# A change to a kernel

A Trainium2 kernel in Tile for eight cores. Each change is traced through the code before it is run; then its result is given, and at the end why.

## The inputs

From the reference program:

~~~python
kernel_name = 'mk_macaron_d1_jaxref_r8_4e8ae1'
~~~

The reference program's inputs, by name, type and shape, before any split over the cores:

~~~text
L0_attn_x: bfloat16 [4, 512, 128]
L0_attn_in_proj_w: bfloat16 [512, 128]
L0_attn_conv_w: bfloat16 [256, 1, 4]
L0_attn_conv_b: bfloat16 [256]
L0_attn_x_proj_w: bfloat16 [40, 256]
L0_attn_dt_proj_w: bfloat16 [256, 8]
L0_attn_dt_proj_b: bfloat16 [256]
L0_attn_A_log: bfloat16 [256, 16]
L0_attn_D: bfloat16 [256]
L0_attn_out_proj_w: bfloat16 [128, 256]
L0_ffn_gate_w: bfloat16 [8, 128]
L0_ffn_w1: bfloat16 [8, 512, 128]
L0_ffn_w2: bfloat16 [8, 128, 512]
L0_ffn_w3: bfloat16 [8, 512, 128]
~~~

## The kernel

This version passes the check below.

~~~python
from itertools import zip_longest
from concourse import mybir
import concourse.bass as bass
F32 = mybir.dt.float32
BF = mybir.dt.bfloat16
I32 = mybir.dt.int32
U32 = mybir.dt.uint32
AF = mybir.ActivationFunctionType
OP = mybir.AluOpType
AX = mybir.AxisListType
ET = mybir.EngineType
ALL8 = [list(range(8))]
def input_shard_spec():
    quarter = ("core_b", "hbm")
    return {
        "L0_attn_x": ("core_a", quarter, None),
        "L0_attn_A_log": (quarter, None),
        "L0_attn_dt_proj_w": (quarter, None),
        "L0_attn_dt_proj_b": (quarter,),
        "L0_attn_D": (quarter,),
    }
def weave(*gens):
    for _ in zip_longest(*gens):
        pass
def run(gen):
    for _ in gen:
        pass
def kernel(tc, ins, outs):
    nc = tc.nc
    ins = {k: v[(slice(None),) * len(v.shape)] for k, v in ins.items()}
    with tc.sbuf_pool(name="w", bufs=1) as wp, tc.sbuf_pool(name="a", bufs=1) as ap, \
            tc.sbuf_pool(name="d", bufs=3) as dp, tc.psum_pool(name="ps", bufs=1) as ps:
        with tc.manual_schedule(engines={ET.PE, ET.Activation, ET.DVE, ET.SP}):
            body(tc, nc, ins, outs, wp, ap, dp, ps)
def body(tc, nc, ins, outs, wp, ap, dp, ps):
    V, S, G, T = nc.vector, nc.scalar, nc.gpsimd, nc.tensor
    def pbank(tag="h", bufs=4, dt=F32, shape=(128, 512)):
        return ps.tile(list(shape), dt, name="ps_" + tag, tag=tag, bufs=bufs)
    def mbank(dt=F32, shape=(128, 512)):
        return pbank(tag="m", bufs=1, dt=dt, shape=shape)
    def ybank(shape=(128, 512)):
        return pbank(tag="y", bufs=1, shape=shape)
    def abank(shape=(128, 512)):
        return pbank(tag="acc", bufs=2, shape=shape)
    def abank_bf(shape):
        return pbank(tag="acc", bufs=2, dt=BF, shape=shape)
    x_bf = ap.tile([128, 2, 128], BF, name="x_bf")
    gw = wp.tile([8, 128], BF, name="gw")
    w1T = wp.tile([128, 1, 4096], BF, name="w1T")
    w3T = wp.tile([128, 1, 4096], BF, name="w3T")
    w2T = wp.tile([128, 4, 1024], BF, name="w2T")
    w1f = ins["L0_ffn_w1"].rearrange("e f h -> (e f) h")
    w3f = ins["L0_ffn_w3"].rearrange("e f h -> (e f) h")
    w2f = ins["L0_ffn_w2"].rearrange("e h f -> (e h) f")
    alog = wp.tile([64, 16], BF, name="alog")
    ipn = wp.tile([128, 4, 128], BF, name="ipn")
    opn = wp.tile([128, 256], BF, name="opn")
    xpn = wp.tile([40, 256], BF, name="xpn")
    dtw = wp.tile([64, 8], BF, name="dtw")
    cw = wp.tile([128, 2, 4], BF, name="cw")
    vec = wp.tile([128, 2], BF, name="vec")
    vq = wp.tile([64, 2], BF, name="vq")
    def ld1(dst, src, a, b):
        nc.sync.dma_start_transpose(out=dst[:, :, a * 512:b * 512], in_=src[a * 512:b * 512])
    def ld2(a, b):
        nc.sync.dma_start_transpose(out=w2T[:, :, a * 128:b * 128], in_=w2f[a * 128:b * 128])
    nc.sync.dma_start(out=x_bf[:], in_=ins["L0_attn_x"].rearrange("b p c -> p b c"))
    nc.scalar.dma_start(out=gw[:], in_=ins["L0_ffn_gate_w"])
    S.preload_act_table_set("natural_log_exp_and_others")
    def loads():
        for d_, s_ in ((alog[:], ins["L0_attn_A_log"]), (ipn[:], ins["L0_attn_in_proj_w"].rearrange("(c p) h -> p c h", p=128)),
                       (cw[:], ins["L0_attn_conv_w"].rearrange("(c p) o k -> p c (o k)", p=128)),
                       (dtw[:], ins["L0_attn_dt_proj_w"]),
                       (xpn[:], ins["L0_attn_x_proj_w"]),
                       (opn[:], ins["L0_attn_out_proj_w"]),
                       (vec[:], ins["L0_attn_conv_b"].rearrange("(c p) -> p c", p=128)),
                       (vq[:, 0:1], ins["L0_attn_dt_proj_b"].rearrange("(p o) -> p o", o=1)),
                       (vq[:, 1:2], ins["L0_attn_D"].rearrange("(p o) -> p o", o=1))):
            nc.gpsimd.dma_start(out=d_, in_=s_)
        for a, b in ((0, 2), (2, 5), (5, 8)):
            ld1(w1T, w1f, a, b)
            ld1(w3T, w3f, a, b)
            ld2(a, b)
    hot = wp.tile([128, 512], BF, name="hot")
    V.memset(hot[:], 0.0)
    dt_ = [ap.tile([128, 512], BF, name="dt%d" % j) for j in range(2)]
    dtu = [ap.tile([128, 512], BF, name="dtu%d" % j) for j in range(2)]
    R = wp.tile([128, 8, 8, 16], BF, name="R")
    RA = wp.tile([128, 8, 8, 16], BF, name="RA")
    mhalf = wp.tile([128, 2], F32, name="mhalf")
    V.memset(mhalf[:], -0.5)
    eps_t = wp.tile([128, 1], F32, name="eps_t")
    V.memset(eps_t[:], 1e-5)
    ones = wp.tile([128, 1], BF, name="ones")
    V.memset(ones[:], 1.0)
    onesf = wp.tile([128, 1], F32, name="onesf")
    V.memset(onesf[:], 1.0)
    pid_t = T.partition_id()
    col0 = T.snap((pid_t // 4) * 512)
    pid_v = V.partition_id()
    g4 = V.snap((pid_v // 4) * 4)
    half = V.snap((pid_v // 2) % 2)
    oth = V.snap(1 - half)
    vhs = (half, oth)
    sub = V.snap((pid_v % 2) * 64)
    sbo = V.snap(64 - sub)
    subs = (sub, sbo)
    blocks = [[V.snap(hv * 128 + sv) for sv in subs] for hv in vhs]
    def x_own(j):
        return x_bf[:, j, :]
    idb = wp.tile([128, 128], BF, name="idb")
    idf = wp.tile([128, 128], F32, name="idf")
    G.affine_select(out=idf[:], in_=onesf[:].broadcast_to([128, 128]), compare_op=OP.is_equal, fill=0.0, base=0,
                    pattern=[[-1, 128]], channel_multiplier=1)
    V.tensor_copy(idb[:], idf[:])
    iota8 = wp.tile([128, 8], F32, name="iota8")
    G.iota(iota8[:], pattern=[[1, 8]], base=0, channel_multiplier=0, allow_small_or_imprecise_dtypes=True)
    def warm(src, n, bank=None):
        wpst = (bank or ybank)()
        for _ in range(n):
            T.matmul(wpst[:, 0:src.free_size()], hot[:, 0:128], src, start=True, stop=True)
    loads()
    def g_stats(xt, js, mv):
        st = dp.tile([128, 2, 6], F32, name="st", tag="st")
        for j in js:
            V.bn_stats(st[:, j, :], xt(j))
        yield
        for j in js:
            V.bn_aggr(mv[:, j, :], st[:, j, :])
        yield
    def rstd_pool(mv, r, js):
        jl = slice(js[0], js[-1] + 1)
        v = dp.tile([128, len(js), 1], F32, name="v", tag="v")
        G.tensor_scalar(v[:], mv[:, jl, 1:2], 1e-5, None, OP.add)
        G.tensor_tensor(r[:, jl, :], v[:], mhalf[:, jl].unsqueeze(2), OP.pow)
    def rstd_act(mv, r, js):
        jl = slice(js[0], js[-1] + 1)
        lv = dp.tile([128, len(js), 1], F32, name="lv", tag="lv")
        S.activation(lv[:], mv[:, jl, 1:2], AF.Ln, bias=eps_t[:])
        S.activation(r[:, jl, :], lv[:], AF.Exp, scale=-0.5)
    def apply_ln(out, xt, mv, r, j):
        V.tensor_scalar(out[:, j, :], xt(j), mv[:, j, 0:1], r[:, j, :], OP.subtract, OP.mult)
    class F:
        pass
    def ffn_state():
        f = F()
        f.mv = ap.tile([128, 2, 2], F32, name="mv", tag="mv", bufs=2)
        f.r = ap.tile([128, 2, 1], F32, name="r", tag="r", bufs=2)
        f.xn = ap.tile([128, 2, 128], F32, name="xn", tag="xn", bufs=2)
        f.xnT = ap.tile([128, 2, 128], BF, name="xnT", tag="xnT", bufs=2)
        f.xnTf = ap.tile([128, 2, 128], F32, name="xnTf", tag="xnTf", bufs=2)
        f.wt = ap.tile([128, 2, 8], BF, name="wt", tag="wt", bufs=2)
        return f
    def transp(f, js, gap):
        pt = mbank(shape=(128, 2, 128))
        for j in js:
            T.transpose(pt[:, j, :], f.xn[:, j, :], idf[:])
        for j in js:
            V.tensor_copy(f.xnT[:, j, :], pt[:, j, :])
        jl = slice(js[0], js[-1] + 1)
        V.tensor_copy(f.xnTf[:, jl, :], pt[:, jl, :])
        warm(hot[:, 0:128], gap)
    def g_gate(f, js):
        n = len(js)
        jl = slice(js[0], js[-1] + 1)
        sp = mbank(shape=(128, n, 8))
        for k, j in enumerate(js):
            T.matmul(sp[:, k, :], f.xnTf[:, j, :], gT[:], start=True, stop=True)
        def tl(name, shape, dt=F32):
            return dp.tile([128] + list(shape), dt, name=name, tag="g_" + name, bufs=2)
        s = sp
        yield
        top = tl("top", (n, 8))
        idx = tl("idx", (n, 8), U32)
        for k in range(n):
            V.max(top[:, k, :], s[:, k, :])
        yield
        for k in range(n):
            V.max_index(idx[:, k, :], top[:, k, :], s[:, k, :])
        SH = [128, n, 2, 8]
        tk = top[:, :, 0:2].unsqueeze(3).broadcast_to(SH)
        d = tl("d", (n, 2, 8))
        V.tensor_tensor(d[:], tk, top[:].unsqueeze(2).broadcast_to(SH), OP.subtract)
        yield
        ab = tl("ab", (n, 8))
        V.scalar_tensor_tensor(ab[:], top[:], -1.0, top[:], OP.mult, OP.max)
        th = tl("th", (n, 2, 8))
        S.activation(th[:], d[:], AF.Tanh, scale=0.5)
        yield
        idxf = tl("idxf", (n, 2))
        V.tensor_copy(idxf[:], idx[:, :, 0:2])
        fac = tl("fac", (n, 2, 8))
        V.tensor_tensor(fac[:], tk, ab[:].unsqueeze(2).broadcast_to(SH), OP.max)
        yield
        oh = tl("oh", (n, 2, 8))
        V.tensor_tensor(oh[:], iota8[:].unsqueeze(1).unsqueeze(1).broadcast_to(SH),
                        idxf[:].unsqueeze(3).broadcast_to(SH), OP.is_equal)
        keep = tl("keep", (n, 2, 8))
        V.scalar_tensor_tensor(keep[:], fac[:], 0.02, d[:], OP.mult, OP.is_ge)
        yield
        den = tl("den", (n, 2, 8))
        V.tensor_scalar(den[:], th[:], 1.0, -0.5, OP.add, OP.mult)
        V.memset(keep[:, :, 1, 0:1], 0.0)
        yield
        V.reciprocal(den[:], den[:])
        num = tl("num", (n, 2, 8))
        V.scalar_tensor_tensor(num[:], th[:], 1.0, keep[:], OP.subtract, OP.mult)
        yield
        ee = tl("ee", (n, 2, 8))
        V.tensor_tensor(ee[:], num[:], den[:], OP.mult)
        yield
        ssum = tl("ssum", (n, 2))
        V.tensor_reduce(ssum[:], ee[:], AX.X, OP.add)
        yield
        V.reciprocal(ssum[:], ssum[:])
        yield
        wk = tl("wk", (n, 2, 8))
        V.tensor_tensor(wk[:], oh[:], ssum[:].unsqueeze(3).broadcast_to(SH), OP.mult)
        yield
        V.tensor_tensor(f.wt[:, jl, :], wk[:, :, 0, :], wk[:, :, 1, :], OP.add)
        yield
    def unit_h1(f, e, j):
        h1 = pbank()
        for c in range(4):
            T.matmul(h1[:, c * 128:(c + 1) * 128], w1T[:, 0, e * 512 + c * 128:e * 512 + (c + 1) * 128],
                     f.xnT[:, j, :], start=True, stop=True)
        s1 = ap.tile([128, 512], BF, name="s1", tag="s1", bufs=16)
        S.activation(s1[:], h1[:], AF.Silu)
        return s1
    def unit_h3(e, rhs, s1, mode):
        h3 = pbank()
        for c in range(4):
            T.matmul(h3[:, c * 128:(c + 1) * 128], w3T[:, 0, e * 512 + c * 128:e * 512 + (c + 1) * 128],
                     rhs, start=True, stop=True)
        hh = ap.tile([128, 512], BF, name="hh", tag="hh", bufs=8)
        src = h3
        if mode != "D":
            src = dp.tile([128, 512], BF, name="t3", tag="t3", bufs=4)
            S.copy(src[:], h3[:])
        if mode == "P":
            G.tensor_tensor(hh[:], src[:], s1[:], OP.mult)
            return hh, None
        return hh, lambda: V.tensor_tensor(hh[:], src[:], s1[:], OP.mult)
    def unit_y(e, hh, y, start, stop):
        for c in range(4):
            T.matmul(y, hh[:, c * 128:(c + 1) * 128], w2T[:, c, e * 128:(e + 1) * 128],
                     start=start and c == 0, stop=stop and c == 3)
    idb4 = idb[:].unsqueeze(1).broadcast_to([128, 4, 128])
    vecf = wp.tile([128, 2], F32, name="vecf")
    vqf = wp.tile([64, 2], F32, name="vqf")
    cwo = wp.tile([128, 2, 4], BF, name="cwo")
    wcn = wp.tile([128, 2, 4, 128], BF, name="wcn")
    ipz = wp.tile([128, 1, 128], BF, name="ipz")
    idbr = wp.tile([128, 128], BF, name="idbr")
    xpp = wp.tile([40, 2, 2, 64], BF, name="xpp")
    wc = wp.tile([128, 2, 4, 128], BF, name="wc")
    wz = wp.tile([128, 64], BF, name="wz")
    opT = wp.tile([64, 4, 128], BF, name="opT")
    xpT = wp.tile([128, 2, 32], BF, name="xpT")
    wB = wp.tile([128, 2, 8, 16], BF, name="wB")
    wC = wp.tile([128, 2, 8, 16], BF, name="wC")
    dtwT = wp.tile([8, 64], BF, name="dtwT")
    wdt = wp.tile([128, 2, 64], BF, name="wdt")
    dD = wp.tile([64, 64], BF, name="dD")
    def prep_pool():
        pid_g = G.partition_id()
        hv = G.snap((pid_g // 2) % 2)
        hvs = (hv, G.snap(1 - hv))
        sg = G.snap((pid_g % 2) * 64)
        sgs = (sg, G.snap(64 - sg))
        for c in range(2):
            G.tensor_copy(cwo[:, c:c + 1, :], cw[:, bass.ds(hvs[c], 1), :])
        for a in range(2):
            G.tensor_copy(idbr[:, 64 * a:64 * a + 64], idb[:, bass.ds(sgs[a], 64)])
        for c in range(2):
            G.tensor_tensor(wcn[:, c], ipn[:, bass.ds(hvs[c], 1), :].broadcast_to([128, 4, 128]),
                            cwo[:, c, :].unsqueeze(2).broadcast_to([128, 4, 128]), OP.mult)
        G.tensor_copy(ipz[:], ipn[:, bass.ds(G.snap(hv + 2), 1), :])
        for c in range(2):
            for a in range(2):
                G.tensor_copy(xpp[:, c, a, :], xpn[:, bass.ds(G.snap(hvs[c] * 128 + sgs[a]), 64)])
    def g_prep():
        for c in range(2):
            tp = pbank(shape=(128, 4, 128))
            for k in range(4):
                T.matmul(tp[:, k], wcn[:, c, k, :], idbr[:], start=True, stop=True)
            S.copy(wc[:, c], tp[:])
            yield
    def g_prep_b():
        tz = pbank(shape=(128, 66))
        T.matmul(tz[:, 0:64], ipz[:, 0, :], idbr[:, 0:64], start=True, stop=True)
        T.matmul(tz[:, 64:66], idbr[:], vec[:], start=True, stop=True)
        tp = pbank(dt=BF, shape=(128, 512))
        T.transpose(tp[:8, 0:64], dtw[:], idb[:64, :64])
        for c in range(2):
            T.transpose(tp[:, 64 + c * 40:104 + c * 40], xpp[:, c].rearrange("p a f -> p (a f)"), idb[:40, :40])
        yield
        V.tensor_copy(dtwT[:], tp[:8, 0:64])
        for c in range(2):
            V.tensor_copy(vecf[:, c:c + 1], tz[:, bass.ds(vhs[c] + 64, 1)])
        yield
        V.tensor_copy(wz[:], tz[:, 0:64])
        wps2 = pbank(shape=(128, 2, 64))
        for c in range(2):
            T.matmul(wps2[:, c, :], xpp[0:8, c].rearrange("p a f -> p (a f)"), dtwT[:], start=True, stop=True)
        yield
        V.tensor_copy(xpT[:], tp[:, 64:144].rearrange("p (c f) -> p c f", c=2)[:, :, 8:40])
        V.tensor_copy(vqf[:], vq[:])
        yield
        tq = pbank(dt=BF, shape=(64, 4, 128))
        for r in range(4):
            T.transpose(tq[:, r], opn[:, r * 64:(r + 1) * 64], idb[:])
        V.tensor_copy(wdt[:], wps2[:])
        yield
        S.copy(opT[:], tq[:])
        V.tensor_copy(wB[:], xpT[:, :, 0:16].unsqueeze(2).broadcast_to([128, 2, 8, 16]))
        yield
        V.tensor_copy(wC[:], xpT[:, :, 16:32].unsqueeze(2).broadcast_to([128, 2, 8, 16]))
        V.tensor_scalar(dD[:], idb[:64, :64], vqf[:, 1:2], None, OP.mult)
    f = ffn_state()
    An = wp.tile([64, 16], F32, name="An")
    gT = wp.tile([128, 8], F32, name="gT")
    gps = mbank(dt=BF, shape=(128, 8))
    Ab = wp.tile([64, 16], BF, name="Ab")
    warm(hot[:], 5)
    T.transpose(gps[:], gw[:], idb[:8, :8])
    warm(hot[:], 3)
    for j in range(2):
        run(g_stats(x_own, (j,), f.mv))
        if j:
            V.tensor_copy(gT[:], gps[:])
        rstd_act(f.mv, f.r, (j,))
    S.activation(An[:], alog[:], AF.Exp)
    S.preload_act_table_set("silu_and_others")
    for j in range(2):
        apply_ln(f.xn, x_own, f.mv, f.r, j)
    transp(f, (0, 1), 2)
    V.tensor_scalar(Ab[:], An[:], -1.0, None, OP.mult)
    E0 = wp.tile([128, 120], BF, name="E0")
    ygs = [ap.tile([64, 8, 128], BF, name="ygs%d" % j) for j in range(2)]
    def select(dst, src):
        G.affine_select(out=dst[0:64].rearrange("p i a s -> p (i a) s"), in_=src, compare_op=OP.is_equal, fill=0.0,
                        base=0, pattern=[[-1, 64], [0, 16]], channel_multiplier=1)
    def consts_a():
        select(R, ones[:64].unsqueeze(1).broadcast_to([64, 64, 16]))
    def consts_b():
        select(RA, Ab[:].unsqueeze(1).broadcast_to([64, 64, 16]))
    def consts_c():
        G.affine_select(out=E0[:], in_=ones[:].broadcast_to([128, 120]), compare_op=OP.is_ge, fill=0.0, base=16 * 56,
                        pattern=[[-16, 120]], channel_multiplier=1)
        G.affine_select(out=E0[:], in_=E0[:], compare_op=OP.is_ge, fill=0.0, base=15 - 16 * 56,
                        pattern=[[16, 120]], channel_multiplier=-1)
        for j in range(2):
            G.memset(ygs[j][:], 0.0)
    prep_pool()
    consts_a()
    for t_ in [RA, R] + dt_ + dtu:
        G.memset(t_[64:128], 0.0)
    def g_ffn(f, js, resid, out, order, modes, side_steps, batched, early=0, mid=None, on_done=None, lag=3,
              hold=(), defer=0):
        xs = ap.tile([128, 2, 8, 128], BF, name="xs", tag="xs")
        ready = set()
        st = {"gate": False, "n": 0}
        def g_scale_x(j, q):
            wps = pbank(shape=(128, 4, 128))
            for k in range(4):
                T.matmul(wps[:, k, :], f.wt[:, j, 4 * q + k:4 * q + k + 1].broadcast_to([128, 128]), idb[:],
                         start=True, stop=True)
            V.tensor_tensor(xs[:, j, 4 * q:4 * q + 4, :], wps[:], f.xnT[:, j:j + 1, :].broadcast_to([128, 4, 128]), OP.mult)
            ready.add((j, q))
            yield
        def g_chain():
            for n_, _ in enumerate(g_gate(f, js)):
                if mid is not None and n_ >= 5:
                    next(mid, None)
                yield
            st["gate"] = True
            yield
            for j in js:
                for q in range(2):
                    if (j, q) not in batched:
                        yield from g_scale_x(j, q)
        chain = g_chain()
        sides = [chain]
        s1, tick, todo = {}, 0, []
        ybanks, ycount = {}, {}
        accs, left = {}, {j: sum(4 if (j, q) in batched else 16 for q in range(2)) for j in js}
        full = dict(left)
        outq = []
        def step_side(n):
            for _ in range(0 if hold else n):
                if sides and next(sides[0], "end") == "end":
                    sides.pop(0)
        def acc_mm(j, a, b):
            if j not in accs:
                accs[j] = abank((128, 128))
            T.matmul(accs[j][:], a, b, start=left[j] == full[j], stop=left[j] == 1)
            left[j] -= 1
            if left[j] == 0:
                V.tensor_tensor(out[:, j, :], accs[j][:], resid(j), OP.add)
                outq.append(j)
                if on_done is not None:
                    sides.append(on_done(j, st))
        def do_y(e, j, hh):
            key = (j, e // 4)
            if key not in batched:
                for c in range(4):
                    acc_mm(j, hh[:, c * 128:(c + 1) * 128], w2T[:, c, e * 128:(e + 1) * 128])
                return
            if key not in ybanks:
                ybanks[key] = ybank((128, 4, 128)) if len(ybanks) % 2 == 0 else mbank(shape=(128, 4, 128))
            unit_y(e, hh, ybanks[key][:, e % 4], True, True)
            ycount[key] = ycount.get(key, 0) + 1
            if ycount[key] == 4:
                todo.append((tick + 1, lambda: do_scale(key)))
        def do_scale(key):
            j, q = key
            while not st["gate"]:
                next(chain)
            sc = ap.tile([128, 4, 128], BF, name="sc", tag="sc", bufs=3)
            V.tensor_tensor(sc[:], ybanks[key][:], f.wt[:, j, 4 * q:4 * q + 4].unsqueeze(2).broadcast_to([128, 4, 128]), OP.mult)
            todo.append((tick + 2, lambda: do_acc(j, sc)))
        def do_acc(j, sc):
            for k in range(4):
                acc_mm(j, idb[:], sc[:, k, :])
        def service():
            for it in sorted([i for i in todo if i[0] <= tick], key=lambda i: i[0]):
                todo.remove(it)
                it[1]()
        for kind, unit in order:
            if kind == "h":
                s1[unit] = unit_h1(f, *unit)
                if st["n"] == 0:
                    step_side(early)
                    yield None
                continue
            tick += 1
            if kind == "g":
                e, j = unit
                mode = modes[st["n"]]
                st["n"] += 1
                rhs = f.xnT[:, j, :]
                if (j, e // 4) not in batched:
                    while (j, e // 4) not in ready:
                        next(chain)
                    rhs = xs[:, j, e, :]
                hh, mul = unit_h3(e, rhs, s1[e, j], mode)
                if mul is not None and defer:
                    todo.append((tick + defer, mul))
                elif mul is not None:
                    mul()
                todo.append((tick + (lag + 2 if mode == "P" else lag), lambda e=e, j=j, hh=hh: do_y(e, j, hh)))
            service()
            step_side(side_steps)
            yield None
            while outq:
                yield outq.pop(0)
        while todo:
            tick += 1
            service()
            for g_ in list(sides):
                if next(g_, "end") == "end":
                    sides.remove(g_)
            while outq:
                yield outq.pop(0)
            yield None
        st["n"] = 99
        if mid is not None:
            sides.append(g_prep_b())
        while sides:
            for g_ in list(sides):
                if next(g_, "end") == "end":
                    sides.remove(g_)
    x1 = ap.tile([128, 2, 128], F32, name="x1")
    def ahead(units, look):
        o = [("h", u_) for u_ in units[:look]]
        for n, u_ in enumerate(units):
            if n + look < len(units):
                o.append(("h", units[n + look]))
            o.append(("g", u_))
        return o
    U = [(0, 0), (1, 0), (0, 1), (1, 1), (2, 0), (3, 0), (2, 1), (3, 1), (4, 0), (5, 0), (6, 0), (7, 0),
         (4, 1), (5, 1), (6, 1), (7, 1)]
    order1 = ahead(U[:4], 4)
    for a, b in ((4, 9), (9, 16)):
        order1 += [("h", U[a]), ("h", U[a + 1]), ("w", 0), ("h", U[a + 2]), ("w", 0), ("h", U[a + 3])]
        order1 += ahead(U[a:b], 4)[4:]
    xn2 = ap.tile([128, 2, 128], BF, name="xn2")
    mine = ap.tile([128, 2, 128], BF, name="mine")
    every = ap.tile([128, 2, 8, 128], BF, name="every")
    mv2 = ap.tile([128, 2, 2], F32, name="mv2")
    r2 = ap.tile([128, 2, 1], F32, name="r2")
    def exchange(dst, src, after=None):
        with tc.collective(replica_groups=ALL8, shared_outs=[dst], sems=1) as cc:
            n_ = cc.remote_dma_broadcast_einops(dst, src, remote_sem=cc.sems[0], repeat="R p f -> S p R f")
            cc.wait_inc(cc.sems[0], n_, acquire=[dst])
            if after is not None:
                after()
    def g_ln2(j, st):
        while st["n"] < 16:
            yield
        yield from g_stats(lambda q: x1[:, q, :], (j,), mv2)
        rstd_pool(mv2, r2, (j,))
        yield
        yield
        apply_ln(xn2, lambda q: x1[:, q, :], mv2, r2, j)
        warm(hot[:], 3)
        yield
        pt2 = pbank(dt=BF, shape=(128, 128))
        T.transpose(pt2[:], xn2[:, j, :], idb[:])
        V.tensor_copy(mine[:, j], pt2[:])
        yield
        if j == 1:
            with tc.collective(replica_groups=ALL8, shared_outs=[every[:]], sems=2) as cc:
                ns = [cc.remote_dma_broadcast_einops(every[:, q], mine[:, q, :], remote_sem=cc.sems[q],
                                                     repeat="R p f -> S p R f") for q in range(2)]
                for q in range(2):
                    cc.wait_inc(cc.sems[q], ns[q], acquire=[every[:, q]])
            consts_b()
            consts_c()
        yield
    u = [ap.tile([128, 2, 512], BF, name="u%d" % j) for j in range(2)]
    sz = [ap.tile([64, 512], BF, name="sz%d" % j) for j in range(2)]
    Br = [ap.tile([128, 512], BF, name="Br%d" % j) for j in range(2)]
    Cr = [ap.tile([128, 512], BF, name="Cr%d" % j) for j in range(2)]
    x2 = ap.tile([128, 2, 128], F32, name="x2")
    x3 = ap.tile([128, 2, 128], BF, name="x3")
    yall = [ap.tile([64, 8, 128], BF, name="yall%d" % j) for j in range(2)]
    yo = [ap.tile([64, 4, 128], BF, name="yo%d" % j) for j in range(2)]
    yps = {}
    def conv(J, c):
        up = pbank()
        xj = every[:, J].rearrange("p r t -> p (r t)")
        for k in (3, 2, 1, 0):
            T.matmul(up[:, 3 - k:512], wc[:, c, k, :], xj[:, bass.ds(col0, 509 + k)], start=(k == 3), stop=(k == 0))
        S.activation(u[J][:, c, :], up[:], AF.Silu, bias=vecf[:, c:c + 1])
    def gate_z(J):
        zp = pbank(shape=(64, 512))
        T.matmul(zp[:], wz[:], every[:, J].rearrange("p r t -> p (r t)")[:, bass.ds(col0, 512)], start=True, stop=True)
        S.activation(sz[J][:], zp[:], AF.Silu)
    banks = {}
    def pre_proj(J):
        bk = (pbank(shape=(64, 512)), pbank(), (ybank, mbank)[J](shape=(128, 512)))
        banks[J] = bk
        for c in range(2):
            T.matmul(bk[0][:], wdt[:, c], u[J][:, c, :], start=(c == 0), stop=(c == 1))
        S.activation(dt_[J][0:64], bk[0][:], AF.Softplus, bias=vqf[:, 0:1])
    def proj_bc(J):
        for q, w_ in ((1, wB), (2, wC)):
            for c in range(2):
                T.matmul(banks[J][q][:], w_[:, c].rearrange("p a b -> p (a b)"), u[J][:, c, :], start=(c == 0), stop=(c == 1))
    def pre_rest(J):
        V.tensor_copy(Br[J][:], banks[J][1][:])
        V.tensor_tensor(dtu[J][0:64], dt_[J][0:64], u[J][0:64, 0, :], OP.mult)
        V.tensor_copy(Cr[J][:], banks[J][2][:])
    def pre_rest_act(J):
        S.copy(Br[J][:], banks[J][1][:])
        S.copy(Cr[J][:], banks[J][2][:])
    def yp_start(J):
        yps[J] = abank((64, 512))
        T.matmul(yps[J][:], dD[:], u[J][0:64, 0, :], start=True, stop=False)
    dBs, hss, dAs, pend, nmm = {}, {}, {}, [], {0: 0, 1: 0}
    ON_POOL = (1, 4, 10)
    def front(k):
        J, i = k // 8, k % 8
        p1, p2 = pbank(), pbank()
        for p_, w_, x_ in ((p1, RA, dt_), (p2, R, dtu)):
            T.matmul(p_[:], w_[:, i].rearrange("p a b -> p (a b)"), x_[J][:], start=True, stop=True)
        dAs[k] = dp.tile([128, 512], F32, name="dA", tag="dA", bufs=8)
        dBs[k] = dp.tile([128, 512], BF, name="dB", tag="dB", bufs=8)
        S.activation(dAs[k][:], p1[:], AF.Exp)
        if k < 2:
            V.tensor_tensor(dBs[k][:], p2[:], Br[J][:], OP.mult)
        else:
            dx = dp.tile([128, 512], BF, name="dx", tag="dx", bufs=6)
            S.copy(dx[:], p2[:])
            G.tensor_tensor(dBs[k][:], dx[:], Br[J][:], OP.mult)
    def hc(k, slot):
        hC = dp.tile([128, 512], BF, name="hC", tag="hC", bufs=6)
        eng, lag = (G, 3) if k in ON_POOL else (V, 1)
        eng.tensor_tensor(hC[:], hss[k][:], Cr[k // 8][:], OP.mult)
        pend.append((slot + lag, k, hC))
    def e0(it):
        pend.remove(it)
        J, i = it[1] // 8, it[1] % 8
        if J not in yps:
            yp_start(J)
        nmm[J] += 1
        T.matmul(yps[J][:], E0[:, 56 - 8 * i:120 - 8 * i], it[2][:], start=False, stop=(nmm[J] == 8))
    def g_back(k, slot):
        hss[k] = dp.tile([128, 512], BF, name="hs", tag="hs", bufs=6)
        V.tensor_tensor_scan(hss[k][:], dAs[k][:], dBs[k][:], 0.0, OP.mult, OP.add)
        yield
        if k % 8:
            hc(k - 1, slot)
            yield
        if k % 8 == 7:
            hc(k, slot)
            for it in [q for q in pend if q[1] // 8 == k // 8]:
                e0(it)
        for it in [q for q in pend if q[0] <= slot]:
            e0(it)
    def finish_half(J):
        assert nmm[J] == 8
        V.tensor_tensor(ygs[J][:, bass.ds(g4, 4), :], yps[J][:].rearrange("p (h t) -> p h t", h=4),
                        sz[J][:].rearrange("p (h t) -> p h t", h=4), OP.mult)
        with tc.collective(replica_groups=ALL8, shared_outs=[yall[J][:]], sems=1) as cc:
            n_ = cc.remote_dma_broadcast_einops(yall[J][:], ygs[J][:], remote_sem=cc.sems[0], rearrange="R p S f -> S p R f")
            cc.wait_inc(cc.sems[0], n_, acquire=[yall[J][:]])
    f2 = ffn_state()
    fin = ap.tile([128, 2, 8, 128], BF, name="fin")
    def store(j):
        for g in range(2):
            nc.sync.dma_start(out=outs[0][2 * g + j].rearrange("(q p) c -> p q c", p=128), in_=fin[:, j, 4 * g:4 * g + 4, :])
    hold0 = [1]
    def g_second(j):
        V.tensor_copy(yo[j][:], yall[j][:, bass.ds(g4, 4), :])
        op_ = pbank(shape=(128, 128))
        for r in range(4):
            T.matmul(op_[:], yo[j][:, r], opT[:, r, :], start=(r == 0), stop=(r == 3))
        yield
        V.tensor_tensor(x2[:, j, :], op_[:], x1[:, j, :], OP.add)
        xv = lambda q: x2[:, q, :]
        yield from g_stats(xv, (j,), f2.mv)
        rstd_pool(f2.mv, f2.r, (j,))
        yield
        apply_ln(f2.xn, xv, f2.mv, f2.r, j)
        yield
        transp(f2, (j,), 1)
        yield
        for q in g_ffn(f2, (j,), xv, x3, ahead([(e, j) for e in range(8)], 3), ("PPPPAPAA", "DPDAPDAD")[j], 2, ((j, 0),), 2,
                       hold=(hold0, ())[j], defer=1):
            if q is not None:
                exchange(fin[:, j], x3[:, j, :], lambda: store(j))
            yield
    with tc.manual_schedule(engines={ET.Pool}):
        for q in g_ffn(f, (0, 1), x_own, x1, order1, "DADADPDPDPDPDADD", 2, ((0, 0), (1, 0)), 1, g_prep(), g_ln2):
            pass
        conv(0, 0)
        gate_z(0)
        conv(0, 1)
        gate_z(1)
        conv(1, 0)
        conv(1, 1)
        pre_proj(0)
        proj_bc(0)
        pre_proj(1)
        S.preload_act_table_set("natural_log_exp_and_others")
        pre_rest(0)
        yp_start(0)
        warm(hot[:], 2, abank)
        nf, second = 0, iter(())
        front(0)
        front(1)
        front(2)
        proj_bc(1)
        front(3)
        nf = 4
        for slot in range(1, 17):
            for y_, _ in enumerate(g_back(slot - 1, slot)):
                if slot == 5 and y_ == 0:
                    V.tensor_tensor(dtu[1][0:64], dt_[1][0:64], u[1][0:64, 0, :], OP.mult)
                if slot == 9 and y_ == 0:
                    finish_half(0)
                    second = g_second(0)
                for _ in range(1 if slot >= 11 else 0):
                    next(second, None)
            if slot == 3:
                pre_rest_act(1)
            while nf < (slot + 4 if slot < 7 else (10, 11, 13, 14, 16)[min(slot, 11) - 7]):
                front(nf)
                nf += 1
                if nf == 16:
                    S.preload_act_table_set("silu_and_others")
            warm(hot[:], 1, abank if slot < 6 else ybank)
        finish_half(1)
        hold0.clear()
        for _ in range(2):
            next(second, None)
        third = g_second(1)
        weave(third, second)
~~~

## The check

Each version is built for the chip and then run in the instruction-level simulator with its race detector on. The run must end, and the outputs must be finite and agree with the reference within bounds. A version can fail by a data race, a semaphore race, a deadlock, NaN or inf, wrong values, a read of memory that it has not written, or a refusal by the build. The simulator fills memory that was never written with NaN and refuses most reads of bytes that still belong to an earlier tile. Tile gives a tile its slot at its first write; tiles of one tag take their slots in the order in which the code first writes them, while other ready work may be reordered; a deadlock over slots is found when the kernel is built. The race detector takes semaphore waits and drains, with what follows from them, as order. Queue order serves between TensorE's matmuls and transposes, except in the row-tile case below; on another engine it does not order a compute instruction's write after an earlier compute instruction's read, whatever the distance. It also counts as data races, when nothing orders them, two engines on one PSUM bank and 32-partition quadrant, reads included; two matmuls from different row tiles of one tiling mode into one bank and quadrant; and two Pool instructions in which different Q7 cores both read or both write the same 16 partitions, the cores being counted from each operand's start partition. A wait on an engine's compute instruction covers its earlier compute instructions. Most reads of SBUF or PSUM bytes last written under another tensor's name are refused, padding included.

## Change 1, to the kernel above

~~~diff
--- before.py
+++ after.py
@@ -356,8 +356,7 @@
     consts_a()
     for t_ in [RA, R] + dt_ + dtu:
         G.memset(t_[64:128], 0.0)
-    def g_ffn(f, js, resid, out, order, modes, side_steps, batched, early=0, mid=None, on_done=None, lag=3,
-              hold=(), defer=0):
+    def g_ffn(f, js, resid, out, order, modes, side_steps, batched, early=0, mid=None, on_done=None, lag=3, defer=0):
         xs = ap.tile([128, 2, 8, 128], BF, name="xs", tag="xs")
         ready = set()
         st = {"gate": False, "n": 0}
@@ -388,7 +387,7 @@
         full = dict(left)
         outq = []
         def step_side(n):
-            for _ in range(0 if hold else n):
+            for _ in range(n):
                 if sides and next(sides[0], "end") == "end":
                     sides.pop(0)
         def acc_mm(j, a, b):
@@ -612,7 +611,6 @@
     def store(j):
         for g in range(2):
             nc.sync.dma_start(out=outs[0][2 * g + j].rearrange("(q p) c -> p q c", p=128), in_=fin[:, j, 4 * g:4 * g + 4, :])
-    hold0 = [1]
     def g_second(j):
         V.tensor_copy(yo[j][:], yall[j][:, bass.ds(g4, 4), :])
         op_ = pbank(shape=(128, 128))
@@ -622,14 +620,18 @@
         V.tensor_tensor(x2[:, j, :], op_[:], x1[:, j, :], OP.add)
         xv = lambda q: x2[:, q, :]
         yield from g_stats(xv, (j,), f2.mv)
-        rstd_pool(f2.mv, f2.r, (j,))
+        if j == 0:
+            rstd_act(f2.mv, f2.r, (j,))
+            S.preload_act_table_set("silu_and_others")
+        else:
+            rstd_pool(f2.mv, f2.r, (j,))
         yield
         apply_ln(f2.xn, xv, f2.mv, f2.r, j)
         yield
         transp(f2, (j,), 1)
         yield
         for q in g_ffn(f2, (j,), xv, x3, ahead([(e, j) for e in range(8)], 3), ("PPPPAPAA", "DPDAPDAD")[j], 2, ((j, 0),), 2,
-                       hold=(hold0, ())[j], defer=1):
+                       defer=1):
             if q is not None:
                 exchange(fin[:, j], x3[:, j, :], lambda: store(j))
             yield
@@ -663,19 +665,14 @@
                 if slot == 9 and y_ == 0:
                     finish_half(0)
                     second = g_second(0)
-                for _ in range(1 if slot >= 11 else 0):
+                for _ in range(0 if slot < 11 else 1 if slot < 14 else 3):
                     next(second, None)
             if slot == 3:
                 pre_rest_act(1)
             while nf < (slot + 4 if slot < 7 else (10, 11, 13, 14, 16)[min(slot, 11) - 7]):
                 front(nf)
                 nf += 1
-                if nf == 16:
-                    S.preload_act_table_set("silu_and_others")
-            warm(hot[:], 1, abank if slot < 6 else ybank)
+            warm(hot[:], 1, abank if slot < 6 else pbank)
         finish_half(1)
-        hold0.clear()
-        for _ in range(2):
-            next(second, None)
         third = g_second(1)
         weave(third, second)
~~~

### Trace

1. The hunks in order.
 - The g_ffn signature loses `hold=()`, and `step_side` now loops `range(n)`. This affects when the gate chain advances (PSUM tags m and h, SBUF tags `g_*`, `xs`).
 - `hold0 = [1]` is deleted.
 - In g_second, j=0 uses `rstd_act` plus a silu preload where `rstd_pool` stood (tag `lv`, `eps_t`, `f2.r`). The g_ffn call drops `hold`.
 - In the slot loop, `second` gets 1 step per yield for slots 11 to 13 and 3 from slot 14. The `nf == 16` preload is gone, and warm uses pbank (tag h, 4 bufs) where it used ybank.
 - `hold0.clear()` and two nexts of `second` are removed.

2. Names. `hold` and `hold0` appeared in the signature, in `step_side`, in the definition, in the call and in the clear, and all five are gone. The first `g_ffn(f, (0, 1), ...)` call passes `lag` and `defer` by default. `next(second, None)` and `weave(third, second)` both accept an exhausted generator. No dangling name remains.

3. Where does `second` stand in each slot? g_back(k) with k=slot-1 yields twice for k=10..15, once after the scan and once after `hc(k-1, slot)`. That gives steps 1-2 in slot 11, 3-4 in slot 12, 5-6 in slot 13, 7-12 in slot 14, 13-18 in slot 15 and 19-24 in slot 16.
 - Step 1 is the yo copy and op_. Step 2 is x2 and bn_stats. Step 3 is bn_aggr. Step 4 is rstd_act and the preload. Step 5 is apply_ln. Step 6 is transp.
 - Steps 7-10 are h0..h3, which yield because `st["n"] == 0`. Steps 11-18 are g0..g7, ticks 1..8.
 - After that comes the drain loop.

4. Activation tables. Could an Exp follow the silu preload, or a Silu precede it? The front counts are 10, 11, 13, 14, 16 for slots 7 to 11, so front(14) and front(15), the last Exps, are emitted at the end of slot 11. Step 4 runs in slot 12 and issues Ln and Exp under `natural_log_exp_and_others`, which the Trainium skill's ScalarE page lists as holding both. The preload comes next, and the first Silu is step 7. The Act queue is strict FIFO, so the set matches the functions.

5. New operands of rstd_act: `mv[:, 0:1, 1:2]` is written by bn_aggr in step 3, `eps_t` by memset at the start, `lv` by Ln before Exp reads it, and `f2.r[:, 0:1, :]` by Exp before apply_ln in step 5. All are SBUF fp32 on ScalarE. j=1 still writes `r[:, 1:2, :]` from Pool. Every read has its writer.

6. Tag y has one buffer. Can a second y tile be first written while one awaits its reader? Modes "PPPPAPAA" put do_y for e0..e3 at ticks 6, 7, 8, 9 (lag+2=5).
 - The bank opens at step 16 (tick 6, slot 15). e1 follows at step 17, e2 at step 18, and e3 at step 19 in slot 16. do_scale reads it at tick 10, step 20.
 - A warm at the end of slot 15 falls inside that life. With ybank it would wait on a DVE read that needs PE matmuls queued behind the warm.
 - The changed line `abank if slot < 6 else pbank` puts it on tag h. transp's default-ybank warm falls in step 6, before opening.
 - third's transp comes after step 20, so the life of the y bank is undisturbed.

7. Tag h has four buffers. Is any h tile held across four newer first writes? `unit_h1` is read at once by Silu. `unit_h3` for modes P and A is read at once by `S.copy`. g_scale_x is read at once by DVE, front's p1 and p2 by Act, and the warm tile has no reader. op_ is written in step 1 and read in step 2; between them come `hc(9, 11)` and no h tile.
 - third has D units with `defer=1`: h3 of e0 is followed by h1 of e4 and h3 of e1, then `service()` issues the multiply. Two newer tiles fit.
 - If `second` still ran beside third, its tiles would add to that count, so its end has to be fixed.

8. Does `second` end before third? The e4 do_y is at tick 8, e6 at 10, and e5 and e7 at 11. do_scale at tick 10 posts do_acc at tick 12. `left` starts at 4+16=20: e4, e6, e5 and e7 take 16, and do_acc takes 4. Step 21 is tick 11. Step 22 is tick 12, where x3 is written, outq yields 0 and the exchange is issued. Step 23 is the `yield None`, and step 24 ends the generator. Slot 16 offers steps 19-24, so `second` is exhausted before third starts, and third's D tiles run alone.

9. Gate chain without hold. The chain advances two per yield from step 7: g_gate has 13 yields, gate True is the 14th, and g_scale_x is the 15th. h0 does 1-2, h3 does 7-8, g0 does 9-10, g2 does 13-14, and g3 does 15-16. e4 at g4 needs `(0, 1)` in `ready`, and it was added at g3. do_scale at step 20 finds the gate set, so wt is written. `sp` (tag m, one buffer) is written at chain step 1, and its last read, max_index, is at chain step 3, emitted in h1. No other m tile is written in between: transp's was read in step 6, and the J=1 bank by `pre_rest_act(1)` in slot 3.

10. Tag acc has two buffers. yps[0] is last read by finish_half(0) in slot 9. yp_start(1) comes in slot 11, since hc(8) is pending for slot 11. accs[0] opens at step 18, slot 15, in the other buffer, and is read at step 22. third's accs come after `finish_half(1)`. Two live at most.

11. SBUF tags. `xs` has one buffer: written at g3, last read by g7's matmuls at step 18, and third's copy follows. `hh`: at tick 6, e0..e5 are live, six of eight. Mode A's t3 is read one tick later, within four. `s1` has 16 buffers. No tile is stranded.

12. Collectives change order: exchange for `fin[:, 0]` now precedes finish_half(1). Can cores wait crosswise? The order is Python-static, so all eight issue it alike. x3[:, 0] depends on yall[0], the earlier exchange, and nothing after it. The work left in slot 16 after step 22, hc(15), the e0 matmuls and the warm, is DVE and PE. Each exchange opens its own `tc.collective` with `sems=1`; how semaphore numbers are recycled is not printed. The destinations fin[:, 0] and yall[1] are distinct, and store(0) follows its wait. Nothing printed makes a cycle.

13. Values. Pow and Ln/Exp compute the same (var+eps)^-0.5. ScalarE's exp error, up to 165 ULP on that page's measurement, is tiny against bf16 operands, and the first layer uses the same function. Routing could differ only at a near tie.

14. Weighing: no step reached a fault. The riskiest new access is the y bank now held open across the slot 15 warm, closed by the `pbank` choice in the warm line; next is third's D tiles, closed by `second` ending at step 24. The residual doubt is the reordered collective. The version is expected to pass.

Verdict before the run: it passes the check (chance of passing: 85 in 100).

### Result

The version passed the check.

## Why change 1 passed

A near version deadlocked:

~~~text
concourse.bass_interp.DeadlockException: Deadlock detected!
Tile ps_y_1263 (needed by I-1264, InstMatmult from kernel.py::121) is waiting for a slot of tag 'y' of pool 'ps' (bufs=1); all of that tag's slots are held by ps_y_1225.
If the tiles on a line above must be live at the same time, raise bufs= for their tag or give some of them another tag.
Core 0, ins I-1267, InstMatmult from kernel.py::246 deadlocked waiting for instruction I-1264, InstMatmult from kernel.py::121 to start in instruction I-1267
Core 0, ins I-1268, InstMatmult from kernel.py::246 deadlocked waiting for instruction I-1267, InstMatmult from kernel.py::246 to start in instruction I-1268
[cut]
~~~

From that version to this one:

~~~diff
--- before.py
+++ after.py
@@ -673,5 +673,5 @@
                 front(nf)
                 nf += 1
-            warm(hot[:], 1, abank if slot < 6 else ybank)
+            warm(hot[:], 1, abank if slot < 6 else pbank)
         finish_half(1)
         third = g_second(1)
~~~

The weakest place is tag `y`, which has one buffer. In slots 14 to 16 the change advances `second` three steps at each of two yields, so step 16 (tick 6, `do_y` of e0) opens the y bank in slot 15. `V.tensor_tensor(sc[:], ybanks[key][:], ...)` reads it only at step 20, in slot 16, after `unit_y` for e1 to e3. The slot 15 warm falls in between. `abank if slot < 6 else pbank` puts that warm on tag `h`, where its tile competes with nothing unread.

The near version differs only there, with `ybank`. Its message says that `ps_y_1263`, needed by I-1264 (the matmul in `warm`), waits for the slot held by `ps_y_1225`. I-1267 and I-1268 are `T.matmul(y, hh[...], ...)` in `unit_y`, and the first waits for I-1264 to start. They are e3's matmuls: step 19 is the only `unit_y` call left after the slot 15 warm and before the scaling read. That read needs them, so the bank is never released.

The rule comes from the message, the stated check and the kernel's `tc.manual_schedule`, which lists `ET.PE`: a tile takes its slot at first write, and where `tc.manual_schedule` fixes TensorE's order, later TensorE work stays behind the blocked matmul. The build finds the deadlock, so no program reaches a chip.

The original kernel used `ybank` safely: one step per yield from slot 11 gives 12 steps by slot 16, and two more after it, so step 16 was not reached inside the loop. In its `weave`, the warm of third's `transp` came after e3's matmuls (step 19), so the scaling read could still run and free the bank.

The trace in hindsight. The forecast was right, and step 6 decided it: it predicted that with `ybank` the warm "would wait on a DVE read that needs PE matmuls queued behind the warm", which is the near version's message. No step that the forecast rests on is false. Step 7 has one detail wrong: Act does not read `p2` of every `front`, since for `front(0)` and `front(1)` (`k < 2`) DVE reads it; both come before the slot loop, so the count for the changed slots stands. The recount agrees: steps 7-12, 13-18 and 19-24 in slots 14 to 16, bank open at 16, scaled at 20, end at 24, 13 `g_gate` yields, six live `hh`. Step 12 left semaphore recycling open because its lines are not printed; the pass settles that for the check, as it does step 13's numeric doubt about `rstd_act`. Neither is settled for the chip.

To carry over. When a change makes an interleaved generator run further inside a loop, recount in which iteration each single-buffer PSUM tile is first written and last read, and check that no filler matmul of the same tag is issued on TensorE between that first write and the last matmul that the read needs.
